# A change to a kernel

A Trainium2 kernel in Tile for eight cores. Each change is traced through the code before it is run; then its result is given, and at the end why.

## The inputs

From the reference program:

~~~python
kernel_name = 'mk_audio_tower_d1_tok_audfeat1024_r4_9bf7d6'
~~~

The reference program's inputs, by name, type and shape, before any split over the cores:

~~~text
x: bfloat16 [16, 256, 256]
L0_tok_W: bfloat16 [512, 256]
L0_tok_b: bfloat16 [256]
L0_attn_Wq: bfloat16 [1024, 256]
L0_attn_Wk: bfloat16 [1024, 256]
L0_attn_Wv: bfloat16 [1024, 256]
L0_attn_Wo: bfloat16 [256, 1024]
L0_attn_bo: bfloat16 [256]
L0_ffn_router_w: bfloat16 [256, 8]
L0_ffn_w1: bfloat16 [8, 256, 256]
L0_ffn_w2: bfloat16 [8, 256, 256]
L0_ffn_shared_gate_up: bfloat16 [256, 512]
L0_ffn_shared_down: bfloat16 [256, 256]
L0_ffn_shared_gate_w: bfloat16 [256, 1]
~~~

## The kernel

This version passes the check below.

~~~python
import contextlib
import concourse.bass as bass
from concourse import mybir
from concourse.libnrt import PhysicalAddress, get_dma_mask_from_physical, logical_to_physical_core_id
from concourse.masks import make_identity
F32 = mybir.dt.float32
BF16 = mybir.dt.bfloat16
U32 = mybir.dt.uint32
I32 = mybir.dt.int32
ACT = mybir.ActivationFunctionType
ALU = mybir.AluOpType
ET = mybir.EngineType
AX = mybir.AxisListType
P = 128
def input_shard_spec():
    return {"x": (("core_a", "core_b", "hbm"), None, None)}
def kernel(tc, ins, outs):
    nc = tc.nc
    out = outs[0]
    x = ins["x"]
    with contextlib.ExitStack() as st:
        cp = st.enter_context(tc.sbuf_pool(name="const", bufs=1))
        wk = st.enter_context(tc.sbuf_pool(name="work", bufs=3))
        dr = st.enter_context(tc.tile_pool(name="dr", bufs=1, space=bass.MemoryType.DRAM))
        pS = st.enter_context(tc.psum_pool(name="psS", bufs=2))
        pM = st.enter_context(tc.psum_pool(name="psM", bufs=4))
        xT = cp.tile([P, 2, 512], BF16, name="xT")
        tw = cp.tile([P, 4, 256], BF16, name="tw")
        tb = cp.tile([P, 256], BF16, name="tb")
        nc.sync.dma_start_transpose(out=xT[:, :, 0:256], in_=x[0])
        twr = ins["L0_tok_W"].rearrange("(k p) e -> p k e", p=P)
        nc.scalar.dma_start(out=tw[:, 2:4], in_=twr[:, 2:4])
        nc.scalar.dma_start(out=tb[:], in_=ins["L0_tok_b"][None, :].to_broadcast([P, 256]))
        nc.scalar.dma_start(out=tw[:, 0:2], in_=twr[:, 0:2])
        nc.sync.dma_start_transpose(out=xT[:, :, 256:512], in_=x[1])
        wT = {w: cp.tile([P, 2, 1024], BF16, name=w + "T") for w in ("Wq", "Wk", "Wv")}
        woT = cp.tile([P, 8, 256], BF16, name="woT")
        for hf in range(2):
            for w in ("Wq", "Wk", "Wv"):
                nc.sync.dma_start_transpose(out=wT[w][:, :, 512 * hf:512 * hf + 512], in_=ins["L0_attn_" + w][512 * hf:512 * hf + 512, :])
        bo = cp.tile([P, 256], BF16, name="bo")
        nc.sync.dma_start(out=bo[:], in_=ins["L0_attn_bo"][None, :].to_broadcast([P, 256]))
        nc.sync.dma_start_transpose(out=woT[:], in_=ins["L0_attn_Wo"][:, :])
        rw = cp.tile([P, 2, 9], BF16, name="rw")
        nc.sync.dma_start(out=rw[:, :, 0:8], in_=ins["L0_ffn_router_w"].rearrange("(k p) e -> p k e", p=P))
        nc.sync.dma_start(out=rw[:, :, 8:9], in_=ins["L0_ffn_shared_gate_w"].rearrange("(k p) e -> p k e", p=P))
        w1 = cp.tile([P, 8, 2, 256], BF16, name="w1")
        w2 = cp.tile([P, 8, 2, 256], BF16, name="w2")
        for hf in range(2):
            sl = slice(4 * hf, 4 * hf + 4)
            nc.sync.dma_start(out=w1[:, sl], in_=ins["L0_ffn_w1"][sl].rearrange("e (k p) f -> p e k f", p=P))
            nc.sync.dma_start(out=w2[:, sl], in_=ins["L0_ffn_w2"][sl].rearrange("e (k p) f -> p e k f", p=P))
        sgu = cp.tile([P, 2, 512], BF16, name="sgu")
        nc.sync.dma_start(out=sgu[:], in_=ins["L0_ffn_shared_gate_up"].rearrange("(k p) f -> p k f", p=P))
        sd = cp.tile([P, 2, 256], BF16, name="sd")
        nc.sync.dma_start(out=sd[:], in_=ins["L0_ffn_shared_down"].rearrange("(k p) f -> p k f", p=P))
        warm = cp.tile([P, 512], BF16, name="warm")
        nc.vector.memset(warm[:], 0.0)
        ones = cp.tile([P, 1], BF16, name="ones")
        nc.vector.memset(ones[:], 1.0)
        tiny = cp.tile([P, 1], BF16, name="tiny")
        nhalf = cp.tile([P, 2], F32, name="nhalf")
        nc.vector.memset(nhalf[:], -0.5)
        keep = cp.tile([P, 1], F32, name="keep")
        nc.vector.memset(keep[:], 1.0)
        nc.vector.memset(keep[0:1, :], 0.0)
        ident = cp.tile([P, P], BF16, name="ident")
        make_identity(nc, ident[:])
        iota = cp.tile([P, 8], F32, name="iota")
        for e in range(8):
            nc.gpsimd.memset(iota[:, e:e + 1], float(e))
        V = cp.tile([P, 4, 16, 65], BF16, name="V")
        nc.gpsimd.memset(V[:, :, :, 64:65], 1.0)
        for t in (0, 2):
            nc.gpsimd.memset(V[0:1, t, :, 64:65], 0.0)
        combb = cp.tile([P, 2, 9, 2], BF16, name="combb")
        recv = cp.tile([P, 7, 4, 256], BF16, name="recv")
        def mm(o, l, r, s, e, **kw):
            return nc.tensor.matmul(o, l, r, start=s, stop=e, **kw)
        h = cp.tile([P, 4, 256], F32, name="h")
        hb = cp.tile([P, 4, 256], F32, name="hb")
        h2 = cp.tile([P, 4, 256], F32, name="h2")
        xnT = cp.tile([P, 2, 512], BF16, name="xnT")
        xn2T = cp.tile([P, 2, 512], BF16, name="xn2T")
        oS = cp.tile([P, 4, 1024], BF16, name="oS")
        oT = cp.tile([P, 8, 512], BF16, name="oT")
        den = cp.tile([P, 2, 8, 2, 2], F32, name="den")
        cb = cp.tile([P, 2, 9, 256], BF16, name="cb")
        mine = cp.tile([P, 4, 256], BF16, name="mine")
        def warmup(n):
            pw = pM.tile([P, 512], F32, name="pw", tag="m")
            for _ in range(n):
                mm(pw[:], warm[:, 0:P], warm[:], True, True)
        def token_proj(b, between=None):
            pr = pM.tile([P, 256], F32, name="pr", tag="m")
            for k in range(2):
                mm(pr[:], xT[:, k, b * 256:b * 256 + 1].to_broadcast([P, P]), tw[:, 2 + k, :], k == 0, k == 1)
            if between:
                between()
            rb = wk.tile([P, 256], BF16, name="rb", bufs=2)
            nc.vector.tensor_tensor(rb[:], pr[:], tb[:], op=ALU.add)
            pp = [pM.tile([P, 256], F32, name="pp", tag="m") for j in range(2)]
            for j in range(2):
                t = 2 * b + j
                for k in range(2):
                    mm(pp[j][:], xT[:, k, t * P:(t + 1) * P], tw[:, k, :], k == 0, False)
            for j in range(2):
                mm(pp[j][:], ident[:], rb[:], False, True)
                nc.scalar.activation(h[:, 2 * b + j, :], pp[j][:], ACT.Gelu)
        lnst = {}
        def bn(src, key, b, js=(0, 1)):
            if (key, b) not in lnst:
                lnst[key, b] = wk.tile([P, 2, 6], F32, name="stt")
            for j in js:
                nc.vector.bn_stats(lnst[key, b][:, j, :], src[:, 2 * b + j, :])
        def ln_stats(src, key, b):
            if (key, b) not in lnst:
                bn(src, key, b)
            stt = lnst[key, b]
            mv = wk.tile([P, 2, 2], F32, name="mv")
            ve = wk.tile([P, 2], F32, name="ve")
            rs = wk.tile([P, 2], F32, name="rs")
            for j in range(2):
                nc.vector.bn_aggr(mv[:, j, :], stt[:, j, :])
            nc.vector.tensor_scalar_add(ve[:], mv[:, :, 1], 1e-5)
            nc.gpsimd.tensor_tensor(rs[:], ve[:], nhalf[:], op=ALU.pow)
            lnst[key, b] = mv, rs
        def ln_norm(src, key, b):
            mv, rs = lnst[key, b]
            xn = wk.tile([P, 2, 256], BF16, name="xn")
            for j in range(2):
                nc.vector.tensor_scalar(xn[:, j, :], src[:, 2 * b + j, :], mv[:, j, 0:1], rs[:, j:j + 1], op0=ALU.subtract, op1=ALU.mult)
            lnst[key, b] = xn
        def ln_transpose(dstT, key, b, eng):
            xn = lnst.pop((key, b))
            pt = pM.tile([P, 2, 256], BF16, name="pt", tag="m")
            for j in range(2):
                for k in range(2):
                    nc.tensor.transpose(pt[:, k, j * P:(j + 1) * P], xn[:, j, k * P:(k + 1) * P], ident[:])
            copy(eng, dstT[:, :, b * 256:(b + 1) * 256], pt[:])
        def copy(eng, o, i):
            if eng == "v":
                nc.vector.tensor_copy(o, i)
            else:
                nc.scalar.copy(o, i)
        def v_proj(t, n):
            pv = pM.tile([P, 8, 64], F32, name="pv", tag="m")
            for k in range(2):
                mm(pv[:], xnT[:, k, t * P:(t + 1) * P], wT["Wv"][:, k, n * 512:(n + 1) * 512], k == 0, k == 1)
            dst = V[:, t, 8 * n:8 * n + 8, 0:64]
            if t % 2 == 0:
                nc.scalar.mul(dst, pv[:], keep[:, 0:1])
            else:
                nc.scalar.copy(dst, pv[:])
        qk = {}
        pqs = {}
        def qk_proj(u):
            b, p = divmod(u, 8)
            pq = pM.tile([P, 2, 256], F32, name="pq", tag="m")
            for i, w in enumerate(("Wq", "Wk")):
                for k in range(2):
                    mm(pq[:, i, :], wT[w][:, k, p * P:(p + 1) * P], xnT[:, k, b * 256:(b + 1) * 256], k == 0, k == 1)
            pqs[u] = pq
        def qk_copy(u):
            qk[u] = wk.tile([P, 2, 256], BF16, name="qk", bufs=5)
            pq = pqs.pop(u)
            if u == 0:
                nc.vector.tensor_copy(qk[u][:, 0], pq[:, 0])
                nc.scalar.copy(qk[u][:, 1], pq[:, 1])
            else:
                nc.vector.tensor_copy(qk[u][:], pq[:])
        pe = {}
        def scores(u):
            ps = pS.tile([P, 2, 2, 256], F32, name="ps", tag="s")
            t = qk.pop(u)
            for kt in range(2):
                for hh in range(2):
                    r = slice(64 * hh, 64 * hh + 64)
                    mm(ps[:, hh, kt, :], t[r, 1, kt * P:(kt + 1) * P], t[r, 0, :], True, True)
            pe[u] = wk.tile([P, 2, 2, 256], BF16, name="pe", bufs=3)
            nc.scalar.activation(pe[u][:], ps[:], ACT.Exp, scale=0.125)
        def safe_attention(b):
            toks = slice(b * 256, b * 256 + 256)
            Vf = V[:].rearrange("p t h d -> p t (h d)")
            with tc.For_i(0, 8, 1) as p:
                pq = pM.tile([P, 2, 256], F32, name="pq", tag="m")
                for i, w in enumerate(("Wq", "Wk")):
                    for k in range(2):
                        mm(pq[:, i, :], wT[w][:, k, bass.ds(p * P, P)], xnT[:, k, toks], k == 0, k == 1)
                t = wk.tile([P, 2, 256], BF16, name="qks", bufs=1)
                nc.vector.tensor_copy(t[:], pq[:])
                ps = pS.tile([P, 2, 2, 256], F32, name="ps", tag="s")
                for qt in range(2):
                    for hh in range(2):
                        r = slice(64 * hh, 64 * hh + 64)
                        mm(ps[:, hh, qt, :], t[r, 0, qt * P:(qt + 1) * P], t[r, 1, :], True, True)
                mx = wk.tile([P, 2, 2], F32, name="mx", bufs=1)
                nc.vector.reduce_max(mx[:], ps[:, :, :, 1:256], axis=AX.X)
                nc.vector.tensor_scalar_mul(mx[:], mx[:], -0.125)
                pr = wk.tile([P, 2, 2, 256], BF16, name="prs", bufs=1)
                for hh in range(2):
                    for qt in range(2):
                        nc.scalar.activation(pr[:, hh, qt, :], ps[:, hh, qt, :], ACT.Exp, bias=mx[:, hh, qt:qt + 1], scale=0.125)
                nc.vector.memset(pr[:, :, :, 0:1], 0.0)
                pt = pM.tile([P, 2, 2, 256], BF16, name="ptp", tag="m")
                for hh in range(2):
                    for qt in range(2):
                        for kt in range(2):
                            nc.tensor.transpose(pt[:, hh, kt, qt * P:(qt + 1) * P], pr[:, hh, qt, kt * P:(kt + 1) * P], ident[:])
                pp = wk.tile([P, 2, 2, 256], BF16, name="pps", bufs=1)
                nc.vector.tensor_copy(pp[:], pt[:])
                po = pM.tile([P, 2, 2, 65], F32, name="po", tag="m")
                for qt in range(2):
                    for hh in range(2):
                        for kt in range(2):
                            mm(po[:, qt, hh, :], pp[:, hh, kt, qt * P:(qt + 1) * P], Vf[:, 2 * b + kt, bass.ds(p * 130 + hh * 65, 65)], kt == 0, kt == 1)
                dn = wk.tile([P, 2, 2], F32, name="dns", bufs=1)
                nc.vector.tensor_scalar_add(dn[:], po[:, :, :, 64], 1e-10)
                nc.vector.reciprocal(dn[:], dn[:])
                ob = wk.tile([P, 2, 2, 64], BF16, name="obs", bufs=1)
                nc.vector.tensor_tensor(ob[:], po[:, :, :, 0:64], dn[:].unsqueeze(3).to_broadcast([P, 2, 2, 64]), op=ALU.mult)
                pto = pM.tile([P, 256], BF16, name="pto", tag="m")
                for j in range(2):
                    nc.tensor.transpose(pto[:, j * P:(j + 1) * P], ob[:, j].rearrange("p h d -> p (h d)"), ident[:])
                nc.vector.tensor_copy(oT[:, bass.ds(p, 1), toks].rearrange("p o t -> p (o t)"), pto[:])
        pos = {}
        def attend(u):
            b, p = divmod(u, 8)
            pp = pe.pop(u)
            po = pM.tile([P, 2, 2, 65], F32, name="po", tag="m")
            for qt in range(2):
                for hh in range(2):
                    for kt in range(2):
                        mm(po[:, qt, hh, :], pp[:, hh, kt, qt * P:(qt + 1) * P], V[:, 2 * b + kt, 2 * p + hh, :], kt == 0, kt == 1)
            pos[u] = po
        def attend_den(u):
            b, p = divmod(u, 8)
            nc.vector.tensor_scalar_add(den[:, b, p], pos[u][:, :, :, 64], 1e-10)
        rcs = {}
        def attend_rec(u):
            b, p = divmod(u, 8)
            rcs[u] = wk.tile([P, 2, 2], F32, name="rc")
            nc.vector.reciprocal(rcs[u][:], den[:, b, p])
        def attend_norm(u):
            b, p = divmod(u, 8)
            ov = oS[:, 2 * b:2 * b + 2, p * P:(p + 1) * P].rearrange("p t (h d) -> p t h d", h=2)
            nc.vector.tensor_tensor(ov, pos.pop(u)[:, :, :, 0:64], rcs.pop(u)[:].unsqueeze(3).to_broadcast([P, 2, 2, 64]), op=ALU.mult)
        def o_transpose(u, eng):
            b, p = divmod(u, 8)
            pto = pM.tile([P, 256], BF16, name="pto", tag="m")
            for j in range(2):
                nc.tensor.transpose(pto[:, j * P:(j + 1) * P], oS[:, 2 * b + j, p * P:(p + 1) * P], ident[:])
            copy(eng, oT[:, p, b * 256:(b + 1) * 256], pto[:])
        def wo_proj(b, j):
            py = pM.tile([P, 256], F32, name="py", tag="m")
            t = 2 * b + j
            for p in range(8):
                mm(py[:], oT[:, p, t * P:(t + 1) * P], woT[:, p, :], p == 0, p == 7)
            nc.vector.tensor_tensor(h2[:, t, :], py[:], hb[:, t, :], op=ALU.add)
        rt = {}
        def router_logits(b):
            pl = pM.tile([P, 2, 9], F32, name="pl", tag="m")
            for j in range(2):
                t = 2 * b + j
                for k in range(2):
                    mm(pl[:, j, :], xn2T[:, k, t * P:(t + 1) * P], rw[:, k, :], k == 0, k == 1)
            lg = wk.tile([P, 2, 9], F32, name="lg")
            nc.vector.tensor_copy(lg[:], pl[:])
            rt[b] = [lg]
        def router_top(b):
            lg = rt[b][0]
            top = wk.tile([P, 2, 8], F32, name="top")
            idx = wk.tile([P, 2, 8], U32, name="idx")
            for j in range(2):
                nc.vector.max(out=top[:, j, :], in_=lg[:, j, 0:8])
            for j in range(2):
                nc.vector.max_index(idx[:, j, :], top[:, j, :], lg[:, j, 0:8])
            nc.vector.tensor_tensor(lg[:, :, 0:8], lg[:, :, 0:8], top[:, :, 0:1].to_broadcast([P, 2, 8]), op=ALU.subtract)
            rt[b] = [lg, idx]
        def router_tanh(b):
            lg, idx = rt[b]
            th = wk.tile([P, 2, 9], F32, name="thr")
            nc.scalar.activation(th[:], lg[:], ACT.Tanh, scale=0.5)
            rt[b] = [th, idx]
        def router_rest(b):
            th, idx = rt[b]
            idf = wk.tile([P, 2, 2], F32, name="idf")
            ex = wk.tile([P, 2, 8], F32, name="ex")
            m1 = wk.tile([P, 2, 8], F32, name="m1")
            m2 = wk.tile([P, 2, 8], F32, name="m2")
            sm = wk.tile([P, 2], F32, name="sm")
            rsm = wk.tile([P, 2], F32, name="rsm")
            ib = iota[:].unsqueeze(1).to_broadcast([P, 2, 8])
            nc.vector.tensor_copy(idf[:], idx[:, :, 0:2])
            yield
            nc.vector.tensor_scalar(ex[:], th[:, :, 0:8], -1.0, 1.0, op0=ALU.mult, op1=ALU.add)
            yield
            nc.vector.tensor_tensor(m1[:], ib, idf[:, :, 0:1].to_broadcast([P, 2, 8]), op=ALU.is_equal)
            yield
            nc.vector.reciprocal(ex[:], ex[:])
            yield
            nc.vector.tensor_tensor(m2[:], ib, idf[:, :, 1:2].to_broadcast([P, 2, 8]), op=ALU.is_equal)
            yield
            nc.vector.scalar_tensor_tensor(ex[:], th[:, :, 0:8], 1.0, ex[:], op0=ALU.add, op1=ALU.mult)
            yield
            nc.vector.tensor_tensor(m1[:], m1[:], m2[:], op=ALU.add)
            yield
            nc.vector.reduce_sum(sm[:], ex[:], axis=AX.X)
            yield
            nc.vector.tensor_tensor(m1[:], m1[:], ex[:], op=ALU.mult)
            yield
            nc.vector.reciprocal(rsm[:], sm[:])
            yield
            nc.vector.tensor_scalar(combb[:, b, 8, :].unsqueeze(2), th[:, :, 8:9], 0.5, 0.5, op0=ALU.mult, op1=ALU.add)
            yield
            nc.vector.tensor_tensor(combb[:, b, 0:8, :].rearrange("p e j -> p j e"), m1[:], rsm[:].unsqueeze(2).to_broadcast([P, 2, 8]), op=ALU.mult)
        def steps(g, n=99):
            for _ in range(n):
                if next(g, "end") == "end":
                    break
        def router_spread(b):
            cd = dr.tile([18, P], BF16, name="cd%d" % b, tag="cd%d" % b)
            with nc.allow_non_contiguous_dma(reason="2304 combine weights, transposed on their way to DRAM"):
                nc.sync.dma_start(out=cd[:].rearrange("x p -> p x"), in_=combb[:, b].rearrange("p e j -> p (e j)"))
            cf = cd[:].rearrange("(e j) p -> e (j p)", j=2)
            for lo, hi in ((0, 4), (4, 9)):
                nc.sync.dma_start(out=cb[:, b, lo:hi], in_=cf[lo:hi].unsqueeze(0).to_broadcast([P, hi - lo, 256]))
        acc = {}
        pgs = {}
        hss = {}
        def moe_hidden(b, j):
            toks = slice(b * 256, b * 256 + 256)
            ps = pS.tile([P, 2, 2, 256], F32, name="ps", tag="s")
            for i in range(2):
                for f in range(2):
                    for k in range(2):
                        lw = w1[:, 2 * j + i, k, f * P:(f + 1) * P] if j < 4 else sgu[:, k, i * 256 + f * P:i * 256 + (f + 1) * P]
                        mm(ps[:, i, f, :], lw, xn2T[:, k, toks], k == 0, k == 1)
            if (b, j) not in hss:
                hss[b, j] = wk.tile([P, 2, 2, 256], BF16, name="hs", bufs=10)
            hs = hss[b, j]
            n = 2 if j < 4 else 1
            nc.scalar.activation(hs[:, 0:n], ps[:, 0:n], ACT.Silu)
            if j == 4:
                pgs[b] = ps
        def moe_gate(b):
            hs = hss[b, 4]
            nc.vector.tensor_tensor(hs[:, 0], hs[:, 0], pgs.pop(b)[:, 1], op=ALU.mult)
        def moe_scale(b, j):
            hs = hss[b, j]
            for i in range(2 if j < 4 else 1):
                nc.vector.tensor_tensor(hs[:, i], hs[:, i], cb[:, b, 2 * j + i:2 * j + i + 1, :].to_broadcast([P, 2, 256]), op=ALU.mult)
        def moe_out(b, j, t, last):
            hs = hss[b, j]
            first = (b, t) not in acc
            if first:
                acc[b, t] = pM.tile([P, 256], F32, name="acc", tag="m")
            n = 2 if j < 4 else 1
            for i in range(n):
                for f in range(2):
                    r2 = w2[:, 2 * j + i, f, :] if j < 4 else sd[:, f, :]
                    mm(acc[b, t][:], hs[:, i, f, t * P:(t + 1) * P], r2, first and i == 0 and f == 0, last and i == n - 1 and f == 1)
        def finish(b, t):
            nc.vector.tensor_tensor(mine[:, 2 * b + t, :], acc[b, t][:], h2[:, 2 * b + t, :], op=ALU.add)
        st.enter_context(tc.manual_schedule(engines={ET.PE, ET.Activation, ET.DVE, ET.Pool, ET.SP}))
        warmup(6)
        token_proj(0)
        bn(h, "a", 0)
        ln_stats(h, "a", 0)
        token_proj(1)
        nc.scalar.activation(tiny[:], ones[:], ACT.Exp)
        warmup(4)
        ln_norm(h, "a", 0)
        ln_transpose(xnT, "a", 0, "v")
        qk_proj(0)
        qk_copy(0)
        v_proj(0, 0)
        v_proj(1, 0)
        qk_proj(1)
        scores(0)
        qk_copy(1)
        qk_proj(2)
        qk_copy(2)
        bn(h, "a", 1)
        ln_stats(h, "a", 1)
        for t in range(4):
            nc.gpsimd.tensor_tensor(hb[:, t, :], h[:, t, :], bo[:], op=ALU.add)
        for s in range(7):
            nc.gpsimd.memset(recv[:, s], 0.0)
        cc = st.enter_context(tc.collective(replica_groups=[list(range(8))], shared_outs=[recv[:]], sems=3))
        late = {1: [lambda: v_proj(0, 1), lambda: ln_norm(h, "a", 1)], 2: [lambda: v_proj(1, 1)], 3: [lambda: ln_transpose(xnT, "a", 1, "v")],
                4: [lambda: v_proj(2, 0)], 5: [lambda: v_proj(3, 0)],
                9: [lambda: wo_proj(0, 0), lambda: bn(h2, "b", 0, (0,)), lambda: wo_proj(0, 1), lambda: bn(h2, "b", 0, (1,)), lambda: ln_stats(h2, "b", 0)],
                10: [lambda: v_proj(2, 1), lambda: ln_norm(h2, "b", 0)],
                11: [lambda: v_proj(3, 1), lambda: ln_transpose(xn2T, "b", 0, "a")],
                12: [lambda: router_logits(0), lambda: router_top(0)]}
        g1 = wk.tile([P, 64], F32, name="g1", bufs=1)
        g2 = wk.tile([P, 64], F32, name="g2", bufs=1)
        cnt = wk.tile([P, 1], F32, name="cnt", bufs=1)
        cntb = wk.tile([P, 1], BF16, name="cntb", bufs=1)
        flag = wk.tile([1, 1], I32, name="flag", bufs=1)
        dall = den[:].rearrange("p a b c d -> p (a b c d)")
        rest = None
        for u in range(16):
            if u + 1 < 16:
                scores(u + 1)
            attend(u)
            if u == 13:
                router_tanh(0)
                rest = router_rest(0)
            attend_den(u)
            if rest:
                steps(rest, 1)
            attend_rec(u)
            if u + 3 < 16:
                qk_proj(u + 3)
                qk_copy(u + 3)
            if rest:
                steps(rest, 2)
            if u == 15:
                nc.vector.tensor_scalar(g1[:], dall, 1e-2, None, op0=ALU.is_ge)
            attend_norm(u)
            for f in late.get(u, ()):
                f()
            if u == 14:
                moe_hidden(0, 0)
            if rest:
                steps(rest, 4)
            if u == 14:
                steps(rest)
                router_spread(0)
            if u:
                o_transpose(u - 1, "v" if u == 15 else "a")
        def send(i, ts):
            for arm in tc.SwitchCoreId([ET.Pool], n=512):
                r = arm.logical % 8
                if r == 0:
                    if i == 0:
                        cc.wait_entry_barrier(synchronizes=[recv[:]])
                    total = 0
                    for s in range(1, 8):
                        sp = logical_to_physical_core_id(arm.logical + s, arm.node_id_4)
                        total += bin(get_dma_mask_from_physical(sp, arm.pa.phys)).count("1")
                    cc.wait_inc(cc.sems[i], total, acquire=[recv[:, :, ts, :]])
                else:
                    dp = logical_to_physical_core_id(arm.logical - r, arm.node_id_4)
                    pa = PhysicalAddress.from_phys(dp, node_id=arm.node_id_4)
                    cc.remote_dma(recv[:, r - 1, ts, :], mine[:, ts, :], remote_sem=cc.sems[i], pid=pa.pnc, routing_id=pa.rid, dma_engine_mask=get_dma_mask_from_physical(arm.pa.phys, dp))
        ot = out.rearrange("(r b) n d -> n r b d", b=2)
        def store(b, j):
            for lo, hi in (((127, 255),) if j else ((15, 127), (0, 15))):
                s = slice(0, 128) if j else slice(lo + 1, hi + 1)
                nc.sync.dma_start(out=ot[lo:hi, 0, b, :], in_=mine[s, 2 * b + j, :])
            for lo, hi in (((127, 255),) if j else ((15, 127), (0, 15))):
                s = slice(0, 128) if j else slice(lo + 1, hi + 1)
                nc.sync.dma_start(out=ot[lo:hi, 1:8, b, :], in_=recv[s, :, 2 * b + j, :])
        nc.vector.scalar_tensor_tensor(g2[:], dall, 1e30, g1[:], op0=ALU.is_le, op1=ALU.mult)
        nc.vector.reduce_sum(cnt[:], g2[:], axis=AX.X)
        nc.vector.tensor_copy(cntb[:], cnt[:])
        moe_hidden(0, 1)
        pf = pM.tile([1, 1], F32, name="pf", tag="m")
        mm(pf[:], cntb[:], ones[:], True, True)
        nc.vector.tensor_copy(flag[:], pf[:])
        o_transpose(15, "v")
        moe_hidden(0, 2)
        good = nc.values_load(flag[0:1, 0:1], min_val=0, max_val=8192)
        with tc.If(good < 8192):
            for b in range(2):
                safe_attention(b)
            for j in range(2):
                wo_proj(0, j)
            ln_stats(h2, "b", 0)
            ln_norm(h2, "b", 0)
            ln_transpose(xn2T, "b", 0, "a")
            router_logits(0)
            router_top(0)
            router_tanh(0)
            steps(router_rest(0))
            router_spread(0)
            for j in range(3):
                moe_hidden(0, j)
        wo_proj(1, 0)
        bn(h2, "b", 1, (0,))
        wo_proj(1, 1)
        bn(h2, "b", 1, (1,))
        ln_stats(h2, "b", 1)
        moe_scale(0, 0)
        moe_hidden(0, 3)
        ln_norm(h2, "b", 1)
        moe_out(0, 0, 0, False)
        moe_out(0, 0, 1, False)
        ln_transpose(xn2T, "b", 1, "v")
        moe_hidden(0, 4)
        moe_scale(0, 1)
        router_logits(1)
        router_top(1)
        router_tanh(1)
        moe_out(0, 1, 0, False)
        moe_out(0, 1, 1, False)
        rest = router_rest(1)
        moe_scale(0, 2)
        steps(rest, 3)
        moe_gate(0)
        steps(rest)
        router_spread(1)
        moe_out(0, 2, 0, False)
        moe_out(0, 2, 1, False)
        moe_hidden(1, 4)
        moe_scale(0, 3)
        moe_hidden(1, 0)
        moe_out(0, 3, 0, False)
        moe_out(0, 3, 1, False)
        moe_scale(0, 4)
        for t in range(2):
            moe_out(0, 4, t, True)
            finish(0, t)
        send(0, slice(0, 2))
        store(0, 1)
        store(0, 0)
        moe_gate(1)
        moe_hidden(1, 1)
        moe_hidden(1, 2)
        moe_hidden(1, 3)
        for j in range(5):
            moe_scale(1, j)
        for t in range(2):
            for j in range(5):
                moe_out(1, j, t, j == 4)
            finish(1, t)
            send(1 + t, slice(2 + t, 3 + t))
            store(1, t)
~~~

## The check

Each version is built for the chip and then run in the instruction-level simulator with its race detector on. The run must end, and the outputs must be finite and agree with the reference within bounds. A version can fail by a data race, a semaphore race, a deadlock, NaN or inf, wrong values, a read of memory that it has not written, or a refusal by the build. The simulator fills memory that was never written with NaN and refuses most reads of bytes that still belong to an earlier tile. Tile gives a tile its slot at its first write; tiles of one tag take their slots in the order in which the code first writes them, while other ready work may be reordered; a deadlock over slots is found when the kernel is built. The race detector takes semaphore waits and drains, with what follows from them, as order. Queue order serves between TensorE's matmuls and transposes, except in the row-tile case below; on another engine it does not order a compute instruction's write after an earlier compute instruction's read, whatever the distance. It also counts as data races, when nothing orders them, two engines on one PSUM bank and 32-partition quadrant, reads included; two matmuls from different row tiles of one tiling mode into one bank and quadrant; and two Pool instructions in which different Q7 cores both read or both write the same 16 partitions, the cores being counted from each operand's start partition. A wait on an engine's compute instruction covers its earlier compute instructions. Most reads of SBUF or PSUM bytes last written under another tensor's name are refused, padding included.

## Change 1, to the kernel above

~~~diff
--- before.py
+++ after.py
@@ -31,7 +31,7 @@
         twr = ins["L0_tok_W"].rearrange("(k p) e -> p k e", p=P)
         nc.scalar.dma_start(out=tw[:, 2:4], in_=twr[:, 2:4])
         nc.scalar.dma_start(out=tb[:], in_=ins["L0_tok_b"][None, :].to_broadcast([P, 256]))
-        nc.scalar.dma_start(out=tw[:, 0:2], in_=twr[:, 0:2])
+        nc.sync.dma_start(out=tw[:, 0:2], in_=twr[:, 0:2])
         nc.sync.dma_start_transpose(out=xT[:, :, 256:512], in_=x[1])
         wT = {w: cp.tile([P, 2, 1024], BF16, name=w + "T") for w in ("Wq", "Wk", "Wv")}
         woT = cp.tile([P, 8, 256], BF16, name="woT")
@@ -282,28 +282,27 @@
             th = wk.tile([P, 2, 9], F32, name="thr")
             nc.scalar.activation(th[:], lg[:], ACT.Tanh, scale=0.5)
             rt[b] = [th, idx]
-        def router_rest(b):
+        def router_mask(b):
             th, idx = rt[b]
             idf = wk.tile([P, 2, 2], F32, name="idf")
-            ex = wk.tile([P, 2, 8], F32, name="ex")
             m1 = wk.tile([P, 2, 8], F32, name="m1")
             m2 = wk.tile([P, 2, 8], F32, name="m2")
+            ib = iota[:].unsqueeze(1).to_broadcast([P, 2, 8])
+            nc.gpsimd.tensor_copy(idf[:], idx[:, :, 0:2])
+            nc.gpsimd.tensor_tensor(m1[:], ib, idf[:, :, 0:1].to_broadcast([P, 2, 8]), op=ALU.is_equal)
+            nc.gpsimd.tensor_tensor(m2[:], ib, idf[:, :, 1:2].to_broadcast([P, 2, 8]), op=ALU.is_equal)
+            nc.gpsimd.tensor_tensor(m1[:], m1[:], m2[:], op=ALU.add)
+            rt[b] = [th, m1]
+        def router_rest(b):
+            th, m1 = rt[b]
+            ex = wk.tile([P, 2, 8], F32, name="ex")
             sm = wk.tile([P, 2], F32, name="sm")
             rsm = wk.tile([P, 2], F32, name="rsm")
-            ib = iota[:].unsqueeze(1).to_broadcast([P, 2, 8])
-            nc.vector.tensor_copy(idf[:], idx[:, :, 0:2])
-            yield
             nc.vector.tensor_scalar(ex[:], th[:, :, 0:8], -1.0, 1.0, op0=ALU.mult, op1=ALU.add)
             yield
-            nc.vector.tensor_tensor(m1[:], ib, idf[:, :, 0:1].to_broadcast([P, 2, 8]), op=ALU.is_equal)
-            yield
             nc.vector.reciprocal(ex[:], ex[:])
             yield
-            nc.vector.tensor_tensor(m2[:], ib, idf[:, :, 1:2].to_broadcast([P, 2, 8]), op=ALU.is_equal)
-            yield
             nc.vector.scalar_tensor_tensor(ex[:], th[:, :, 0:8], 1.0, ex[:], op0=ALU.add, op1=ALU.mult)
-            yield
-            nc.vector.tensor_tensor(m1[:], m1[:], m2[:], op=ALU.add)
             yield
             nc.vector.reduce_sum(sm[:], ex[:], axis=AX.X)
             yield
@@ -375,21 +374,22 @@
         qk_proj(0)
         qk_copy(0)
         v_proj(0, 0)
+        bn(h, "a", 1)
+        qk_proj(1)
+        qk_copy(1)
+        ln_stats(h, "a", 1)
+        scores(0)
         v_proj(1, 0)
-        qk_proj(1)
-        scores(0)
-        qk_copy(1)
         qk_proj(2)
+        ln_norm(h, "a", 1)
         qk_copy(2)
-        bn(h, "a", 1)
-        ln_stats(h, "a", 1)
+        ln_transpose(xnT, "a", 1, "v")
         for t in range(4):
             nc.gpsimd.tensor_tensor(hb[:, t, :], h[:, t, :], bo[:], op=ALU.add)
         for s in range(7):
             nc.gpsimd.memset(recv[:, s], 0.0)
         cc = st.enter_context(tc.collective(replica_groups=[list(range(8))], shared_outs=[recv[:]], sems=3))
-        late = {1: [lambda: v_proj(0, 1), lambda: ln_norm(h, "a", 1)], 2: [lambda: v_proj(1, 1)], 3: [lambda: ln_transpose(xnT, "a", 1, "v")],
-                4: [lambda: v_proj(2, 0)], 5: [lambda: v_proj(3, 0)],
+        late = {2: [lambda: v_proj(0, 1)], 3: [lambda: v_proj(1, 1)], 5: [lambda: v_proj(2, 0)], 6: [lambda: v_proj(3, 0)],
                 9: [lambda: wo_proj(0, 0), lambda: bn(h2, "b", 0, (0,)), lambda: wo_proj(0, 1), lambda: bn(h2, "b", 0, (1,)), lambda: ln_stats(h2, "b", 0)],
                 10: [lambda: v_proj(2, 1), lambda: ln_norm(h2, "b", 0)],
                 11: [lambda: v_proj(3, 1), lambda: ln_transpose(xn2T, "b", 0, "a")],
@@ -407,6 +407,8 @@
             attend(u)
             if u == 13:
                 router_tanh(0)
+                router_mask(0)
+            if u == 14:
                 rest = router_rest(0)
             attend_den(u)
             if rest:
@@ -416,7 +418,7 @@
                 qk_proj(u + 3)
                 qk_copy(u + 3)
             if rest:
-                steps(rest, 2)
+                steps(rest, 1)
             if u == 15:
                 nc.vector.tensor_scalar(g1[:], dall, 1e-2, None, op0=ALU.is_ge)
             attend_norm(u)
@@ -424,13 +426,10 @@
                 f()
             if u == 14:
                 moe_hidden(0, 0)
-            if rest:
-                steps(rest, 4)
-            if u == 14:
                 steps(rest)
                 router_spread(0)
-            if u:
-                o_transpose(u - 1, "v" if u == 15 else "a")
+            if 0 < u < 15:
+                o_transpose(u - 1, "a")
         def send(i, ts):
             for arm in tc.SwitchCoreId([ET.Pool], n=512):
                 r = arm.logical % 8
@@ -458,6 +457,7 @@
         nc.vector.reduce_sum(cnt[:], g2[:], axis=AX.X)
         nc.vector.tensor_copy(cntb[:], cnt[:])
         moe_hidden(0, 1)
+        o_transpose(14, "v")
         pf = pM.tile([1, 1], F32, name="pf", tag="m")
         mm(pf[:], cntb[:], ones[:], True, True)
         nc.vector.tensor_copy(flag[:], pf[:])
@@ -475,6 +475,7 @@
             router_logits(0)
             router_top(0)
             router_tanh(0)
+            router_mask(0)
             steps(router_rest(0))
             router_spread(0)
             for j in range(3):
@@ -484,23 +485,24 @@
         wo_proj(1, 1)
         bn(h2, "b", 1, (1,))
         ln_stats(h2, "b", 1)
+        moe_hidden(0, 3)
+        moe_hidden(0, 4)
         moe_scale(0, 0)
-        moe_hidden(0, 3)
         ln_norm(h2, "b", 1)
+        moe_scale(0, 1)
         moe_out(0, 0, 0, False)
         moe_out(0, 0, 1, False)
         ln_transpose(xn2T, "b", 1, "v")
-        moe_hidden(0, 4)
-        moe_scale(0, 1)
+        moe_out(0, 1, 0, False)
         router_logits(1)
         router_top(1)
         router_tanh(1)
-        moe_out(0, 1, 0, False)
+        router_mask(1)
+        moe_gate(0)
+        rest = router_rest(1)
         moe_out(0, 1, 1, False)
-        rest = router_rest(1)
+        steps(rest, 2)
         moe_scale(0, 2)
-        steps(rest, 3)
-        moe_gate(0)
         steps(rest)
         router_spread(1)
         moe_out(0, 2, 0, False)
~~~

### Trace

1. The hunks, in order.
 - `tw[:, 0:2]` load moves from `nc.scalar` to `nc.sync`, between the two x transposes.
 - `router_rest` is split. `router_mask` does `idf`, `m1`, `m2` and their sum on `nc.gpsimd` and leaves `rt[b] = [th, m1]`. `router_rest` keeps the DVE arithmetic with fewer yields.
 - Prologue: `bn`/`ln_stats`/`ln_norm`/`ln_transpose` for `("a", 1)` move forward, and `v_proj(1, 0)` goes behind `scores(0)` (tags m, s).
 - `late` is rescheduled: `v_proj(0,1)` at 2, `(1,1)` at 3, `(2,0)` at 5, `(3,0)` at 6.
 - Loop: `router_mask(0)` at u=13, generator made at u=14, step counts changed, `o_transpose` only for 0 < u < 15.
 - After the loop: `o_transpose(14, "v")` after `moe_hidden(0, 1)`.
 - In the If: `router_mask(0)`.
 - Tail: `moe_hidden(0,3)` and `(0,4)` earlier; `moe_scale(0,1)`, `moe_out(0,1,0)`, `moe_gate(0)` and the router steps reordered.

2. The `tw` load. Could an ordinary DMA beside `dma_start_transpose` corrupt it? The Trainium skill's DMA page says that a transpose next to ordinary DMAs needs nothing; the corruption needs two transposing streams. Every transpose here stays on `nc.sync`. The slices `tw[:, 0:2]` and `tw[:, 2:4]` are disjoint and Tile makes `token_proj` wait for each. Closed.

3. `router_mask` operands. `idx` is U32 in SBUF and is written by `nc.vector.max_index(idx[:, j, :], ...)` for j=0,1, so both halves exist. `idf` is F32 [P,2,2] and the Pool copy casts indices 0..7 exactly. `ib` is a [P,2,8] view of `iota`, filled by eight Pool memsets. No operand is in PSUM, so the rule that GpSimd cannot touch PSUM is kept. `tensor_tensor` on Pool with SBUF F32 already serves for `pow`; whether `is_equal` is refused there is not stated by the Trainium skill, and nothing printed points to a refusal. Shapes agree: [P,2,8] against [P,2,1] broadcast to [P,2,8].

4. Are the Pool instructions ordered with each other? Copy writes `idf`, the compares read it, the add reads `m1` and `m2`. The GPSIMD page warns that successive Pool instructions are no barrier between Q7 cores. All operands start at partition 0 with 128 partitions, so core k reads only what core k wrote; Tile additionally tracks the RAW edges. DVE's `m1 * ex` and the in-place write come after a Tile wait on Pool. No pair is left without order.

5. Python state of the router. Late at u=12 gives `rt[0] = [lg, idx]`; u=13 runs `router_tanh(0)` giving `[th, idx]`, then `router_mask(0)` giving `[th, m1]`. `rest` is None at u=13, so no step runs. At u=14 the generator is made, `steps(rest, 1)` does the first `ex`, another `steps(rest, 1)` the reciprocal, then `steps(rest)` drains it and writes all nine rows of `combb[:, 0]` before `router_spread(0)`. At u=15 `next(g, "end")` returns "end" and breaks. For b=1, `router_mask(1)` precedes the first `next`, so the unpack sees `m1`. In the If, `router_top` rebuilds `rt[0]` before tanh and mask. `ex`, `sm`, `rsm` are each written before being read, and `sm` sums the finished `ex`. Values are the same function as before.

6. Slots of `m1`, `m2`, `idf`: work tags have 3 slots and first writes are 0, If-0, 1, three tiles. No wait on a slot can arise there.

7. Prologue. Is `h[:, 2:4]` written before `bn(h, "a", 1)`? `token_proj(1)` emits the Gelus earlier on ACT. `lnst["a",1]` goes stt, then (mv, rs), then xn, then popped, in that call order. DVE order: `qk_copy(0)` half, bn, `qk_copy(1)`, aggr, `ln_norm`, `qk_copy(2)`, pt copy. `ln_norm` waits for the Pool `pow`, which stands behind only setup memsets and the identity, and ahead of the hb adds. First writes under m are pq0, pv, pq1, pv, pq2, pt: pt takes a slot released by pq1 or an earlier tile, whose reader precedes the pt copy on DVE. The PE transpose waits for `ln_norm`, which needs nothing later on PE. No cycle.

8. V coverage. `attend(0)` needs heads 0,1 of t=0,1: `v_proj(0,0)`, `(1,0)` in the prologue. `attend(4)` needs heads 8,9 of t=0,1: written at u=2 and u=3. `attend(8)` needs t=2,3 heads 0,1: u=5 and u=6. `attend(12)` needs heads 8,9: u=10 and u=11. `qk_proj(8)` at u=5 reads xnT columns 256:512, now filled before the loop. Every read has its writer in front.

9. `o_transpose`. In the loop u=1..14 does pairs 0..13; 14 and 15 follow the loop. `wo_proj(0, j)` at u=9 needs pairs 0..7, the last done at the end of u=8. `wo_proj(1, j)` comes after the If and both late transposes. If taken, `safe_attention` rewrites `oT` later still. Pair 14's `oS` was written by `attend_norm(14)` on DVE. On DVE the order is g2, cnt, cntb, copy of pto 14, flag; PE has the transpose before `mm(pf...)`, so no loop forms. Tag m: po15 is freed by `attend_norm(15)`, ahead on DVE.

10. Tail, tag s (two slots of 4 KiB, two banks each). Order is (0,3), (0,4), (1,4), (1,0). Does `pgs[0]`, held from (0,4), starve a later one? (1,4) takes the slot of (0,3) after its Silu. (1,0) needs `moe_gate(0)`, which now stands on DVE before all router steps; its inputs are Silu of (0,4) and PE work, both earlier than (1,4). `pgs[1]` then holds one slot, while (1,0) takes the other, and `moe_gate(1)` precedes (1,1) as before. Closed.

11. Tail, tag m: py, py, acc(0,0), acc(0,1), pt, pl. Four live at most once the py readers finish: accs in two slots, pt and pl in the other two. PE order is out(0,0,0), out(0,0,1), transposes, out(0,1,0), pl matmuls, out(0,1,1). DVE order is scale(0,0), `ln_norm`, scale(0,1), pt copy, lg copy. out(0,1,0) waits for scale(0,1), which is ahead of the pt copy; the pt copy waits for transposes that PE has already passed. No crossing. Each acc has its own bank, so `start` at (0,0) does not clear another group's bits, and `first` stays false afterwards.

12. DVE then meets max, max_index, `moe_gate(0)`, and the router steps. The `m1 * ex` product waits for Pool `router_mask(1)`, which waits for max_index only; Pool reaches it before `send(0, ...)`. hs for (0,4) is gated before `moe_scale(0, 4)` and `moe_out(0, 4, ...)`. hs tiles total ten for ten slots.

13. Weighing. No fault was found in ordering, slots, values or first writes. The riskiest new access is DVE's read of the Pool-written `m1`, covered by Tile's dependency on `nc.gpsimd.tensor_tensor(m1[:], m1[:], m2[:], op=ALU.add)`, while the one matter the text does not settle is the legality of `is_equal` on Pool. The forecast is a pass.

Verdict before the run: it passes the check (chance of passing: 88 in 100).

### Result

The version was refused by the build.

~~~text
AssertionError: tensor_tensor on nc.gpsimd: is_equal with in0 dt.float32, in1 dt.float32 and out dt.float32 has no Pool-engine datapath: with a floating-point out the Pool engine runs only pow, or add, subtract and mult on floating-point inputs (neuron-cc: NCC_IBIR766 "the Pool engine only supports pow/add/subtract/mult for float TensorTensor", or NCC_IXCG966 / NCC_IXCG083 when in0 is a 32- or 64-bit integer); use nc.vector.tensor_tensor
~~~

## Trying a fix

The message refuses a `tensor_tensor` on `nc.gpsimd` with op `is_equal`, both inputs `dt.float32` and out `dt.float32`: for a floating-point out the Pool engine has only `pow`, or `add`, `subtract` and `mult` on floating-point inputs. `router_mask` brings this about. `iota`, `idf`, `m1` and `m2` are all F32 tiles, and the change moved the two compares that write `m1` and `m2` from `nc.vector` to `nc.gpsimd`. The `m1` compare is met first; the `m2` compare has the same fault. Step 3 of the trace raised this question and left it open. A repair has to run both compares where `is_equal` exists, so both go to `nc.vector`, as the message advises. The copy is no `tensor_tensor` and the sum is a float `add`, so both stay on Pool.

~~~diff
--- before.py
+++ after.py
@@ -290,6 +290,6 @@
             ib = iota[:].unsqueeze(1).to_broadcast([P, 2, 8])
             nc.gpsimd.tensor_copy(idf[:], idx[:, :, 0:2])
-            nc.gpsimd.tensor_tensor(m1[:], ib, idf[:, :, 0:1].to_broadcast([P, 2, 8]), op=ALU.is_equal)
-            nc.gpsimd.tensor_tensor(m2[:], ib, idf[:, :, 1:2].to_broadcast([P, 2, 8]), op=ALU.is_equal)
+            nc.vector.tensor_tensor(m1[:], ib, idf[:, :, 0:1].to_broadcast([P, 2, 8]), op=ALU.is_equal)
+            nc.vector.tensor_tensor(m2[:], ib, idf[:, :, 1:2].to_broadcast([P, 2, 8]), op=ALU.is_equal)
             nc.gpsimd.tensor_tensor(m1[:], m1[:], m2[:], op=ALU.add)
             rt[b] = [th, m1]
~~~

Both compares return to the engine and operand shapes that the passing kernel used. DVE now waits for the Pool copy of `idx`, and Pool's sum waits for DVE; Tile orders both crossings. The copy needs only `max_index`, already ahead on DVE, and Pool reaches it before `send(0, ...)`, so no cycle forms. No tile is added. What remains is a second fault that the build's refusal hid, in the reordered prologue or tail; none shows in the slot counts. Chance of passing: 86 in 100.

The patched version passed the check.

The run confirms the cause and the forecast: with both compares on `nc.vector` the build accepts the version and the check passes, though the patched version was not run on a chip. The patch cures the fault for the check. It gives up the Pool placement of the two compares and adds a crossing from Pool to DVE and back; the copy and the add stay on Pool. No other printed Pool `tensor_tensor` uses a compare.

## Why change 1 failed

An engine's `tensor_tensor` has to be judged by its op and dtypes together, and the list for Pool comes from the build's message. Before the change both compares stood on `nc.vector`. The Pool `tensor_tensor` instructions that the kernel already had, the `pow` in `ln_stats` and the add into `hb`, are on that list, and so is the add of `m1` and `m2`.

On a chip. The build refuses this version, so no program exists and nothing reaches a chip.

The trace in hindsight. Step 3 went wrong. It said that nothing printed points to a refusal, and leaned on the Pool `pow` as a sign that `tensor_tensor` with F32 operands is served there. One operation accepted on an engine says nothing of another. Step 13 named this legality as unsettled and still forecast a pass, with a chance of 88.

The code held a clue: every Pool `tensor_tensor` in the passing kernel uses `pow` or `add`, while each `is_equal` ran on `nc.vector`, and the change moved both of those to Pool. That made the op the first thing to doubt.

Step 7 slips in two details that change nothing: the `pv` tiles that may give `pt` its slot are read on ACT, not on DVE, and the `pow` for `("a", 0)` also stands ahead of the one that `ln_norm` waits for. Step 4 rests in part on Pool compares that the build never accepted. In the patched version those two run on DVE, between the Pool copy and the Pool add.

To carry over. When a `tensor_tensor` moves from `nc.vector` to `nc.gpsimd`, check the op together with its dtypes: with a floating-point out Pool takes only pow, or add, subtract and mult on floating-point inputs, so a compare such as `is_equal` with an F32 out is refused there and stays on `nc.vector`.
